# A change to a kernel

A Trainium2 kernel in raw Bass. Each change is traced through the code before it is run; then its result is given, and at the end why.

## The inputs

The reference program's inputs, by name, type and shape:

~~~text
x: float32 [3125, 256]
src: int32 [53125]
dst: int32 [53125]
edge_attr_10: float32 [53125, 10]
edge_attr_4: float32 [53125, 4]
edge_weight: float32 [53125]
L0_gnn_w_00_0: float32 [64, 64]
L0_gnn_w_11_0: float32 [64, 64]
L0_gnn_w_01_1: float32 [64, 64]
L0_gnn_w_10_1: float32 [64, 64]
L0_gnn_fc_w1: float32 [10, 64]
L0_gnn_fc_w2: float32 [64, 1]
L1_gnn_W1: float32 [512, 512]
L1_gnn_b1: float32 [512]
L1_gnn_W2: float32 [512, 256]
L1_gnn_b2: float32 [256]
L2_gnn_W: float32 [256, 256]
L2_gnn_att_src: float32 [8, 32]
L2_gnn_att_dst: float32 [8, 32]
L2_gnn_bias: float32 [256]
L2_gnn_ln_gamma: float32 [256]
L2_gnn_ln_beta: float32 [256]
L3_gnn_epsilon: float32 [1, 1]
L3_gnn_w1: float32 [512, 256]
L3_gnn_b1: float32 [512]
L3_gnn_g1: float32 [512]
L3_gnn_beta1: float32 [512]
L3_gnn_w2: float32 [256, 512]
L3_gnn_b2: float32 [256]
L3_gnn_g2: float32 [256]
L3_gnn_beta2: float32 [256]
~~~

## The kernel

This version passes the check below. Parts that the changes do not touch are left out, as marked.

~~~python
from contextlib import ExitStack
import numpy as np
import concourse.bass as bass
import concourse.mybir as mybir
F32 = mybir.dt.float32
I32 = mybir.dt.int32
ALU = mybir.AluOpType
ACT = mybir.ActivationFunctionType
AX = mybir.AxisListType
DVE_ONLY = (mybir.EngineType.DVE,)
PE_ONLY = (mybir.EngineType.PE,)
SP_ONLY = (mybir.EngineType.SP,)
P = 128
N, D = 3125, 256
E = 53125
NW = -(-N // P)
LAST = N - (NW - 1) * P
U = 8
NT = 440
assert NT % U == 0 and NT * P >= E + NW * (P - 1)
ER = 125
EC = E // ER
MUL = 64
HID = 512
HEADS, CH = 8, 32
# ... lines 26 to 29 left out
REC = 7
SRC, DST, EWT, COEF = 0, 1, 2, 3
# ... lines 32 to 38 left out
def wait_at_least(eng, sem, value):
    if not isinstance(value, int) or value > 0:
        eng.wait_ge(sem, value)
def wait_alone(eng, sem, value, waited):
    if not isinstance(value, int) or value > 0:
        eng.wait_ge(sem, value)
        eng.sem_inc(waited, 1)
# ... lines 46 to 62 left out
def lagged(n, lag):
    return not isinstance(n, int) or n >= lag
class Chain:
    def __init__(self, eng, sem, at=0):
        self.eng, self.sem, self.at = eng, sem, at
    def link(self, ins):
        ins.then_inc(self.sem, 1)
        self.at = self.at + 1
        self.eng.wait_ge(self.sem, self.at)
def one(ap):
    return ap.rearrange("p a f -> p (a f)")
def gnn_kernel(nc, x, src, dst, attr10, attr4, ew, w00, w11, w01, w10, fc1, fc2, W1, b1, W2, b2,
               gW, att_s, att_d, gbias, ggam, gbet, eps3, w1, b31, g1, be1, w2, b32, g2, be2, out):
    with ExitStack() as ctx:
        def sb(name, shape, dt=F32):
            return ctx.enter_context(nc.sbuf_tensor(name, shape, dt))
        def sem(name):
            return ctx.enter_context(nc.semaphore(name))
# ... lines 81 to 83 left out
        tab2 = nc.dram_tensor("tab2", (N, D + HEADS), F32, kind="Internal").ap()
# ... lines 85 to 87 left out
        accf = sb("acc", [P, NW * HID + 8 * HID])
        acc0 = accf[:, 0:NW * ACCW].rearrange("p (w f) -> p w f", f=ACCW)
        acc = accf[:, 0:NW * HID].rearrange("p (w f) -> p w f", f=HID)
        wbig = accf[:, NW * HID:]
        big = sb("big", [P, NW * HID])
        ring = sb("ring", [P, U, HID])
        rec = sb("rec", [P, NT, REC])
        wp = sb("wp", [P, NT + 1])
        w128 = wp[:, 1:]
        plan = sb("plan", [P, NT + 2 * U], I32)
        first = plan[0:1, 0:NT]
        win = plan[32:33, :]
# ... lines 100 to 103 left out
        oh = sb("oh", [P, U, P])
        ohk = sb("ohk", [P, 2, 4, P])
        stage = sb("stage", [P, 2, ACCW])
        turned = sb("turned", [P, 2, A0])
        ident = sb("ident", [P, P])
        iota_n = sb("iota_n", [P, P])
# ... lines 110 to 118 left out
        wts = sb("wts", [P, 5 * D + 16])
        rows = ring[:, 2:5, :].rearrange("p u f -> p (u f)")
        ps = ctx.enter_context(nc.psum_tensor("ps", [P, 8, 512], F32))
# ... lines 122 to 143 left out
        cnt = accf[0:ER, o:o + NW + 1]; o += NW + 1
# ... lines 145 to 162 left out
        waited = sem("waited")
        s_in = sem("a_inputs"); s_fc = sem("a_radial_weights"); s_set = sem("a_set"); s_w0 = sem("l0_weights")
        s_p = sem("a_pool"); s_blk = sem("b_block"); s_blkT = sem("b_turned"); s_cpT = sem("b_turned_kept")
# ... lines 166 to 394 left out
        s_g = [sem(f"gathered_{u}") for u in range(U)]
# ... lines 396 to 399 left out
        def gather_rows(pool, table, width, s_free, pas, g0, s_rec=None):
# ... lines 401 to 414 left out
        def window_values(eng_only, n, lag):
            _, v = nc.values_load_multi_w_load_instructions(
                win[0:1, bass.ds(n + (U - lag), U)], engines=eng_only, min_val=0, max_val=NW - 1,
                skip_runtime_bounds_check_because="the plan clamps the window")
# ... lines 419 to 425 left out
        s_rec, s_co, s_c0, s_oh, s_o0, s_ohk, s_mm, s_acc = sems(
            "e0", "records", "coef", "coef0", "onehot", "scaled0", "scaled", "products", "added")
        pas = 0
        g0 = 16 * (NT // U) * pas
        ohc = big[:, 0:4 * 4 * P].rearrange("p (b k n) -> p b k n", b=4, k=4)
        with nc.Block() as block:
            @block.sync
            def _(sp):
                with sp.Fori(0, NT // U) as it:
                    _, v = nc.values_load_multi_w_load_instructions(
                        first[0:1, bass.ds(it * U, U)], engines=SP_ONLY, min_val=0, max_val=E,
                        skip_runtime_bounds_check_because="the plan clamps the first edge")
# ... lines 438 to 459 left out
            def _(dve):
                state = {}
                def add(m, u):
                    dve.wait_ge(s_mm, m + 1)
                    wait_at_least(dve, s_acc, m)
                    a = one(acc0[:, bass.ds(state["w"][(u + 3) % U], 1), 0:A0 + 1])
                    p = ps[:, 2 * (u % 4):2 * (u % 4) + 2, :].rearrange("p b f -> p (b f)")[:, 0:A0 + 1]
                    dve.tensor_tensor(a, a, p, ALU.add).then_inc(s_acc, 1)
# ... lines 468 to 503 left out
        s_cp, s_tp, s_tk, s_mm, s_x, s_deg = sems("p0", "sums_kept", "turned", "turned_kept", "products", "added", "degree")
# ... lines 505 to 507 left out
                def step(w, u, i):
                    wait_at_least(act, s_tp, w - 1)
                    act.activation(stage[:, u, 0:A0], one(acc0[:, bass.ds(w, 1), 0:A0]), ACT.Copy).then_inc(s_cp, 1)
# ... lines 511 to 552 left out
        s_wd, s_h, s_t, s_tk, s_mm, s_uk, s_vk, s_st = sems(
# ... lines 554 to 562 left out
                def step(w, u, i):
                    sp.wait_ge(s_uk, w + 1)
                    store_rows(sp, tab1, w, ring[:, u, :], s_st[u])
# ... lines 566 to 577 left out
                def step(w, u, i):
                    dve.wait_ge(s_t, w + 1)
                    wait_at_least(dve, s_mm, w - 1)
                    dve.tensor_copy(turned[:, u, 0:D], ps[:, u, 0:D]).then_inc(s_tk, 1)
                    dve.wait_ge(s_mm, w + 1)
                    dve.tensor_tensor(one(V[:, bass.ds(w, 1), :]), ps[:, 4 + u, :], b1r, ALU.add).then_inc(s_vk, 1)
# ... lines 584 to 592 left out
                def step(w, u, i):
                    wait_at_least(act, s_t, w - 1)
                    act.activation(stage[:, u, 0:D], one(xs[:, bass.ds(w, 1), :]), ACT.Relu,
                                   bias=nbias[:, bass.ds(w, 1)], scale=rstd[:, bass.ds(w, 1)]).then_inc(s_h, 1)
                    if not isinstance(w, int) or w >= 1:
                        keep(w - 1, 1 - u, i - 1 + u)
# ... lines 599 to 621 left out
        s_oh, s_t, s_tk, s_x, s_za, s_z, s_q, s_acc = sems(
            "e1", "onehot", "turned", "turned_kept", "expanded", "hidden_sum", "hidden",
            "products", "added")
        pas = 1
        g0 = 16 * (NT // U) * pas
        with nc.Block() as block:
# ... lines 628 to 636 left out
                def step(n, u, it):
                    act.wait_ge(s_t, n + 1)
                    wait_at_least(act, s_x, n - 1)
                    act.activation(ohk[:, u % 2, 0, :], ps[:, u % 2, 0:P], ACT.Copy).then_inc(s_tk, 1)
                    if lagged(n, 1):
                        relu(n - 1, (u - 1) % U)
# ... lines 643 to 645 left out
            def _(dve):
                state = {}
# ... lines 648 to 652 left out
                def add(m, u):
                    dve.wait_ge(s_q, m + 1)
                    wait_at_least(dve, s_acc, m)
                    a = one(acc[:, bass.ds(state["w"][(u + 3) % U], 1), 0:HID])
                    dve.tensor_tensor(a, a, ps[:, 4 + u % 2, :], ALU.add).then_inc(s_acc, 1)
# ... lines 658 to 673 left out
            def _(pe):
                state = {}
# ... lines 676 to 695 left out
        s_cp, s_tp, s_tk, s_mm, s_t1, s_x = sems("p1", "sums_kept", "turned", "turned_kept", "products", "biased", "added")
        with nc.Block() as block:
# ... lines 698 to 703 left out
                def step(w, u, i):
                    wait_at_least(act, s_tp, w - 1)
                    act.activation(stage[:, u, 0:HID], one(acc[:, bass.ds(w, 1), 0:HID]), ACT.Copy).then_inc(s_cp, 1)
                over_windows(act, step)
            @block.tensor
            def _(pe):
                def step(w, u, i):
# ... lines 711 to 716 left out
                    wait_at_least(pe, s_t1, w - 1)
# ... lines 718 to 720 left out
                    last.then_inc(s_mm, 1)
                over_windows(pe, step)
            @block.vector
            def _(dve):
                dve.wait_ge(s_w, 64)
                def step(w, u, i):
                    dve.wait_ge(s_tp, w + 1)
                    wait_at_least(dve, s_mm, w - 1)
                    dve.tensor_copy(turned[:, u, 0:HID], ps[:, u, :]).then_inc(s_tk, 1)
                    dve.wait_ge(s_mm, w + 1)
                    dve.scalar_tensor_tensor(ring[:, 0, 0:D], b2r, deg[:, bass.ds(w, 1)], ps[:, 4 + u, 0:D],
                                             ALU.mult, ALU.add).then_inc(s_t1, 1)
                    dve.wait_ge(s_t1, w + 1)
                    xw = one(xs[:, bass.ds(w, 1), :])
                    dve.scalar_tensor_tensor(xw, ring[:, 0, 0:D], rdeg[:, bass.ds(w, 1)], xw,
                                             ALU.mult, ALU.add).then_inc(s_x, 1)
                over_windows(dve, step)
                dve.wait_ge(s_x, NW)
        GA = D + 2 * HEADS
        gWa = wts[:, 0:2 * GA].rearrange("p (k f) -> p k f", k=2)
        attr_ = rows[:, 0:2 * D].rearrange("p (s f) -> p s f", s=2)
        h2 = big[:, 0:NW * GA].rearrange("p (w f) -> p w f", f=GA)
        fin = sb("fin", [P, NW, HEADS])
        sm = sb("sm", [P, NW, HEADS])
        nm = 2
        s_wa, s_ch, s_h, s_t, s_tk, s_mm, s_vk, s_st = sems(
            "n2", "scores_weights", "chain", "rows", "turned", "turned_kept", "products",
            "rows_kept", "stored")
        with nc.Block() as block:
# ... lines 750 to 754 left out
                def step(w, u, i):
                    sp.wait_ge(s_vk, w + 1)
                    store_rows(sp, tab2, w, one(h2[:, bass.ds(w, 1), 0:D + HEADS]), s_st)
                    store_rows(sp, tab2a, w, one(h2[:, bass.ds(w, 1), D:D + HEADS]), s_st)
# ... lines 759 to 761 left out
            def _(dve):
# ... lines 763 to 771 left out
                def step(w, u, i):
                    dve.wait_ge(s_t, w + 1)
                    wait_at_least(dve, s_mm, w - 1)
                    dve.tensor_copy(turned[:, u, 0:D], ps[:, u, 0:D]).then_inc(s_tk, 1)
                    dve.wait_ge(s_mm, w + 1)
                    dve.tensor_copy(one(h2[:, bass.ds(w, 1), :]), ps[:, 2 + u, 0:GA]).then_inc(s_vk, 1)
# ... lines 778 to 780 left out
            def _(act):
                norm_root(act, nm)
                def step(w, u, i):
                    wait_at_least(act, s_t, w - 1)
                    act.activation(stage[:, u, 0:D], one(xs[:, bass.ds(w, 1), :]), ACT.Relu,
                                   bias=nbias[:, bass.ds(w, 1)], scale=rstd[:, bass.ds(w, 1)]).then_inc(s_h, 1)
                over_windows(act, step)
            @block.gpsimd
            def _(pool):
                accumulate_clear(pool, s_clr, D + HEADS, 2)
            @block.tensor
            def _(pe):
                pe.wait_ge(s_wa, 1)
                def step(w, u, i):
                    pe.wait_ge(s_h, w + 1)
                    wait_at_least(pe, s_tk, w - 1)
                    for k in range(2):
                        last = nc.tensor.transpose(ps[:, u, P * k:P * (k + 1)], stage[:, u, P * k:P * (k + 1)], ident[:, :])
                    last.then_inc(s_t, 1)
                    pe.wait_ge(s_tk, w + 1)
                    wait_at_least(pe, s_vk, w - 1)
                    for k in range(2):
                        last = nc.tensor.matmul(ps[:, 2 + u, 0:GA], turned[:, u, P * k:P * (k + 1)], gWa[:, k, :],
                                                start=(k == 0), stop=(k == 1))
                    last.then_inc(s_mm, 1)
                over_windows(pe, step)
# ... lines 807 to 820 stand in the diff
        lst = small[0:TH, o + 3 * P:o + 4 * P]
# ... lines 822 to 953 stand in the diff
                    ch.link(dve.tensor_tensor(lst[:, 0:P - 1], dT[:, 1:P], dT[:, 0:P - 1], ALU.not_equal))
# ... lines 955 to 1070 stand in the diff
        def heads(ap):
            return ap.rearrange("p w (h c) -> p w h c", c=CH)
        def per_head(ap):
            return ap.rearrange("p w (h o) -> p w h o", o=1).to_broadcast([P, NW, HEADS, CH])
        o2 = acc[:, :, 0:D]
        s_ch, s_s, s_p, s_n = sems("p2", "chain", "self_exponent", "self_weight", "normed")
        with nc.Block() as block:
            @block.sync
            def _(sp):
                for row, src_ in ((gb, gbias), (gg, ggam), (gB, gbet)):
                    sp.dma_start(row, bcast_row(src_, D)).then_inc(s_w, 16)
                sp.wait_ge(s_w, 160)
            @block.scalar
            def _(act):
                act.wait_ge(s_s, 1)
                act.activation(sm[:, :, :], sm[:, :, :], ACT.Exp).then_inc(s_p, 1)
                norm_root(act, 3)
                with act.Fori(0, NW) as w:
                    ow = one(o2[:, bass.ds(w, 1), :])
                    act.activation(ow, ow, ACT.Identity, bias=nbias[:, bass.ds(w, 1)],
                                   scale=rstd[:, bass.ds(w, 1)]).then_inc(s_n, 1)
            @block.vector
            def _(dve):
                ch = Chain(dve, s_ch)
                ch.link(dve.tensor_tensor(sm[:, :, :], h2[:, :, D:D + HEADS], h2[:, :, D + HEADS:GA], ALU.add))
                ch.link(dve.scalar_tensor_tensor(sm[:, :, :], sm[:, :, :], SLOPE, sm[:, :, :], ALU.mult, ALU.max))
                dve.tensor_tensor(sm[:, :, :], sm[:, :, :], fin[:, :, :], ALU.subtract).then_inc(s_s, 1)
                dve.wait_ge(s_p, 1)
                den = acc[:, :, GQ:GQ + HEADS]
                ch.link(dve.tensor_tensor(den, acc[:, :, D:GQ], sm[:, :, :], ALU.add))
# ... lines 1101 to 1119 left out
        with nc.Block() as block:
            @block.sync
            def _(sp):
                sp.dma_start(w1n, w1.rearrange("(r p) f -> p r f", p=P)).then_inc(s_w, 16)
                sp.dma_start(w2n, w2.rearrange("(r p) f -> p r f", p=P)).then_inc(s_w, 16)
                sp.dma_start(epsn[:, :], eps3.to_broadcast([P, 1])).then_inc(s_w, 16)
# ... lines 1126 to 1135 left out
                    dve.wait_ge(s_t, 2 * g + 2)
                    dve.tensor_copy(w2T[:, 2 * g:2 * g + 2, :].rearrange("p k f -> p (k f)"), ps[:, 2 * g + 1, :]).then_inc(s_tk, 1)
                dve.wait_ge(s_tk, 4)
            @block.tensor
            def _(pe):
                pe.wait_ge(s_w, 208)
                for g in range(2):
                    for r in range(4):
                        last = nc.tensor.transpose(ps[:, 2 * g, P * r:P * (r + 1)], w1n[:, r, P * g:P * (g + 1)], ident[:, :])
                    last.then_inc(s_t, 1)
                    for k in range(2):
                        for r in range(2):
                            c = P * (2 * g + k)
                            last = nc.tensor.transpose(ps[:, 2 * g + 1, D * k + P * r:D * k + P * (r + 1)],
                                                       w2n[:, r, c:c + P], ident[:, :])
                    last.then_inc(s_t, 1)
            @block.scalar
            def _(act):
                norm_root(act, nm)
                with act.Fori(0, NW) as w:
                    act.activation(one(hn[:, bass.ds(w, 1), :]), one(xs[:, bass.ds(w, 1), :]), ACT.Relu,
                                   bias=nbias[:, bass.ds(w, 1)], scale=rstd[:, bass.ds(w, 1)]).then_inc(s_h, 1)
            @block.gpsimd
            def _(pool):
                accumulate_clear(pool, s_clr, D, 3)
        ew8 = dl
        s_oh, s_q, s_acc, s_ew = sems("e3", "onehot", "products", "added", "weights")
        pas = 2
        g0 = 16 * (NT // U * 2 + NG // 2 + 1)
        with nc.Block() as block:
            @block.gpsimd
            def _(pool):
                gather_rows(pool, tab3, D, s_acc, pas, g0)
            @block.vector
            def _(dve):
                state = {}
                def add(m, u):
                    dve.wait_ge(s_q, m + 1)
                    wait_at_least(dve, s_acc, m)
                    a = one(acc[:, bass.ds(state["w"][(u + 2) % U], 1), 0:D])
                    dve.tensor_tensor(a, a, ps[:, u % 2, 0:D], ALU.add).then_inc(s_acc, 1)
                def step(n, u, it):
                    if u == 0:
                        wait_at_least(dve, s_oh, n)
                        dve.tensor_copy(co[:, :, 0], rec[:, bass.ds(n, U), EWT])
                        local_dst(dve, n, it, pas, s_oh, n)
                        state["w"] = window_values(DVE_ONLY, n, 2)
                    wait_at_least(dve, s_q, n + 1 - U)
                    dve.tensor_scalar(oh[:, u, :], iota_n[:, :], dl[:, u:u + 1], co[:, u, 0:1],
                                      ALU.is_equal, ALU.mult).then_inc(s_oh, 1)
                    if lagged(n, 2):
                        add(n - 2, (u - 2) % U)
                over_tiles(dve, step)
                state["w"] = window_values(DVE_ONLY, NT, 2)
                for k in (2, 1):
                    add(NT - k, U - k)
            @block.tensor
            def _(pe):
                def step(n, u, it):
                    pe.wait_ge(s_oh, n + 1)
                    pe.wait_ge(s_g[u], g0 + 16 + it * 16)
                    wait_at_least(pe, s_acc, n - 1)
                    nc.tensor.matmul(ps[:, u % 2, 0:D], oh[:, u, :], ring[:, u, 0:D], start=True, stop=True).then_inc(s_q, 1)
# ... lines 1199 to 1201 left out
        s_g0, s_t, s_tk, s_mm, s_y = sems("p3", "combined", "turned", "turned_kept", "products", "biased")
        with nc.Block() as block:
            @block.sync
            def _(sp):
                for row, src_ in ((r0, b31), (r1, g1), (r2, be1)):
                    sp.dma_start(row, bcast_row(src_, HID)).then_inc(s_w, 16)
                sp.wait_ge(s_w, 256)
            @block.vector
            def _(dve):
                def biased(w, u):
                    dve.wait_ge(s_mm, w + 1)
# ... lines 1213 to 1216 left out
                def step(w, u, i):
                    wait_at_least(dve, s_t, w - 1)
                    dve.scalar_tensor_tensor(stage[:, u, 0:D], one(hn[:, bass.ds(w, 1), :]), epsn[:, 0:1],
                                             one(acc[:, bass.ds(w, 1), 0:D]), ALU.mult, ALU.add).then_inc(s_g0, 1)
                    if lagged(w, 1):
                        biased(w - 1, 1 - u)
# ... lines 1223 to 1227 left out
            def _(act):
                def step(w, u, i):
                    act.wait_ge(s_t, w + 1)
                    wait_at_least(act, s_mm, w - 1)
                    act.activation(turned[:, u, 0:D], ps[:, u, 0:D], ACT.Copy).then_inc(s_tk, 1)
# ... lines 1233 to 1235 left out
            def _(pe):
                def step(w, u, i):
# ... lines 1238 to 1247 left out
                    last.then_inc(s_mm, 1)
# ... lines 1249 to 1251 left out
        s_n, s_ga, s_be, s_r, s_t, s_tk, s_mm, s_y = sems(
            "q3", "normed", "scaled", "shifted", "relu", "turned", "turned_kept", "products", "biased")
        with nc.Block() as block:
            @block.sync
            def _(sp):
                for row, src_ in ((c0, b32), (c1, g2), (c2, be2)):
                    sp.dma_start(row, bcast_row(src_, D)).then_inc(s_w, 16)
                sp.wait_ge(s_w, 304)
            @block.scalar
            def _(act):
                def norm(w, u):
                    wait_at_least(act, s_t, w - 1)
                    act.activation(stage[:, u, 0:HID], one(y1[:, bass.ds(w, 1), :]), ACT.Identity,
                                   bias=nbias[:, bass.ds(w, 1)], scale=rstd[:, bass.ds(w, 1)]).then_inc(s_n, 1)
# ... lines 1266 to 1268 left out
                def step(w, u, i):
                    norm(w, u)
                    if lagged(w, 1):
                        relu(w - 1, 1 - u)
# ... lines 1273 to 1276 left out
            def _(dve):
                def turn(w, u):
                    dve.wait_ge(s_t, w + 1)
                    wait_at_least(dve, s_mm, w - 1)
                    dve.tensor_copy(turned[:, u, 0:HID], ps[:, u, :]).then_inc(s_tk, 1)
# ... lines 1282 to 1304 left out
            def _(pe):
                def turn(w, u):
                    pe.wait_ge(s_r, w + 1)
                    wait_at_least(pe, s_tk, w - 1)
                    for k in range(4):
                        last = nc.tensor.transpose(ps[:, u, P * k:P * (k + 1)], stage[:, u, P * k:P * (k + 1)], ident[:, :])
                    last.then_inc(s_t, 1)
# ... lines 1312 to 1318 left out
                def step(w, u, i):
                    turn(w, u)
                    if lagged(w, 1):
                        products(w - 1, 1 - u)
# ... lines 1323 to 1325 left out
        with nc.Block() as block:
            @block.scalar
            def _(act):
                with act.Fori(0, NW) as w:
                    yw = one(y2[:, bass.ds(w, 1), :])
                    act.activation(yw, yw, ACT.Identity, bias=nbias[:, bass.ds(w, 1)],
                                   scale=rstd[:, bass.ds(w, 1)]).then_inc(s_n, 1)
# ... lines 1333 to 1346 left out
                def step(w, u, i):
                    sp.wait_ge(s_o, w + 1)
                    store_rows(sp, out, w, one(xs[:, bass.ds(w, 1), :]), s_out)
# ... lines 1350 to 1357 left out
def kernel(**inputs):
# ... lines 1359 to 1362 left out
    for name in _INS:
        a = np.ascontiguousarray(inputs[name])
        arrays[f"in_{name}"] = a
        args.append(nc.dram_tensor(f"in_{name}", a.shape, mybir.dt.from_np(a.dtype), kind="ExternalInput").ap())
# ... lines 1367 to 1370 left out
~~~

## The check

Each version is built for the chip and then run in the instruction-level simulator with its race detector on. The run must end, and the outputs must be finite and agree with the reference within bounds. A version can fail by a data race, a semaphore race, a deadlock, NaN or inf, wrong values, a read of memory that it has not written, or a refusal by the build. The simulator fills memory that was never written with NaN and refuses most reads of bytes that still belong to an earlier tile.

## Change 1, to the kernel above

~~~diff
--- before.py
+++ after.py
@@ -807,14 +807,18 @@
         GQ = D + HEADS
         TH = U * HEADS
         NG = NT // U
-        assert NG % 2 == 1
-        ring2 = (ring[:, :, :], wbig.rearrange("p (u f) -> p u f", u=U))
-        oh2 = (oh[:, :, :], turned[:, :, :].rearrange("p a f -> p (a f)")[:, 0:U * P].rearrange("p (u n) -> p u n", u=U))
+        B3 = 3
+        assert NG % B3 == 1
+        spare = big[:, NW * GA:]
+        ring2, oh2 = [], []
+        for k, home in enumerate((ring.rearrange("p u f -> p (u f)"), wbig, spare)):
+            ring2.append(home[:, 0:U * GQ].rearrange("p (u f) -> p u f", u=U))
+            oh2.append(spare[:, U * GQ + k * U * P:U * GQ + (k + 1) * U * P].rearrange("p (u n) -> p u n", u=U))
+        as2 = [wts[:, k * TH:(k + 1) * TH] for k in range(B3)]
         oht = ohk[:, :, :, :].rearrange("p a b n -> p (a b) n")
         small = stage[:, :, :].rearrange("p a f -> p (a f)")
-        as2 = (small[:, 0:TH], small[:, TH:2 * TH])
-        dlx = small[:, 2 * TH:3 * TH]
-        o = 3 * TH
+        dlx = small[:, 0:TH]
+        o = TH
         tT = small[0:TH, o:o + 2 * P]
         aT, dT = tT[:, 0:P], tT[:, P:2 * P]
         rst = small[0:TH, o + 2 * P:o + 3 * P]
@@ -822,132 +826,135 @@
         run = small[0:TH, o + 4 * P:o + 5 * P]
         fl = small[:, o + 5 * P:o + 5 * P + 2 * TH]
         assert o + 5 * P + 2 * TH <= 2 * ACCW
-        idx2 = sb("idx2", [P, 2, U], I32)
-        dl2 = sb("dl2", [P, 2, U])
+        idx2 = sb("idx2", [P, B3, U], I32)
+        dl2 = sb("dl2", [P, B3, U])
         mt = sb("mt", [P, HEADS, U])
         run0 = sb("run0", [P, HEADS, U + 1])
-        m9 = sb("m9", [P, 2, HEADS, U + 1])
+        m9 = sb("m9", [P, B3, HEADS, U + 1])
         kb = sb("kb", [P, U])
-        sa = sb("sa", [P, 2, U + 1, 2 * HEADS])
+        sa = sb("sa", [P, B3, U + 1, 2 * HEADS])
         sself = sb("sself", [P, U, HEADS])
         ex = sb("ex", [P, TH])
-        rr = sb("rr", [P, 2, TH])
+        rr = sb("rr", [P, B3, TH])
         tmp = sb("tmp", [P, GQ])
-        (s_idx2, s_dl2, s_dx, s_oh, s_as, s_t1, s_t1k, s_ch, s_fl, s_t2, s_t2k, s_mm, s_ch2, s_self, s_adk, s_sh, s_r,
+        (s_idx2, s_dl2, s_dx, s_oh, s_as, s_t1, s_t1k, s_ch, s_fl, s_t2, s_t2k, s_mm, s_ch2, s_self, s_sh, s_r,
          s_t4, s_t4k, s_x, s_ex, s_p, s_msg, s_sc, s_q, s_acc, s_set, s_kb, s_fin) = sems(
             "e2", "sources", "local", "dst_by_head", "onehots", "scores", "turned", "turned_kept", "chain", "last",
-            "turned_back", "back_kept", "maxima", "chain2", "self", "dst_scores", "shift", "scale", "onehots_turned",
+            "turned_back", "back_kept", "maxima", "chain2", "self", "shift", "scale", "onehots_turned",
             "onehots_turned_kept", "expanded", "exponent", "weights", "message", "scaled", "products", "added", "set",
-            "restart", "last_shift")
-        s_g2 = [s_g, [sem(f"e2_gathered_{u}") for u in range(U)]]
-        base2 = (16 * (NT // U) * 2, 0)
+            "exponent_chain", "last_shift")
+        s_g2 = [sem(f"e2_gathered_{k}") for k in range(B3)]
         C2 = 13
         def over_groups(eng, step):
-            step(0, 0, 1)
-            step(1, 1, 1)
-            step(2, 0, 2)
-            with eng.Fori(2, NG // 2 + 1) as i:
-                step(i * 2 - 1, 1, i)
-                step(i * 2, 0, i + 1)
+            for g in range(B3):
+                step(g, g, 1)
+            with eng.Fori(1, NG // B3) as i:
+                for b in range(B3):
+                    step(i * B3 + b, b, i + 1)
+            for g in range(NG - 1, NG + 2):
+                step(g, g % B3, g // B3 + 1)
+        def has_a(g):
+            return not isinstance(g, int) or g < NG
+        def has_b(g):
+            return not isinstance(g, int) or 1 <= g <= NG
+        def windows_of(eng_type, n):
+            return nc.values_load_multi_w_load_instructions(
+                win[0:1, bass.ds(n + U, U)], engines=(eng_type,), min_val=0, max_val=NW - 1,
+                skip_runtime_bounds_check_because="the plan clamps the window")[1]
         with nc.Block() as block:
             @block.gpsimd
             def _(pool):
-                def step(g, par, cnt):
-                    if lagged(g, 2):
-                        wait_alone(pool, s_as, g - 1, waited)
-                    pool.tensor_copy(idx2[:, par, :], rec[:, bass.ds(g * U, U), SRC]).then_inc(s_idx2, 1)
+                def step(g, b, cnt):
+                    if not has_a(g):
+                        return
+                    if lagged(g, B3):
+                        wait_alone(pool, s_as, g - 2, waited)
+                    pool.tensor_copy(idx2[:, b, :], rec[:, bass.ds(g * U, U), SRC]).then_inc(s_idx2, 1)
                     wait_alone(pool, s_idx2, g + 1, waited)
                     for u in range(U):
-                        if lagged(g, 2):
-                            wait_alone(pool, s_q, (g - 2) * U + u + 1, waited)
-                        pool.indirect_dma_start(ring2[par][:, u, 0:GQ], None, tab2,
-                                                bass.IndirectOffsetOnAxis(idx2[:, par, u:u + 1], 0)).then_inc(s_g2[par][u], 16)
+                        if lagged(g, B3):
+                            wait_alone(pool, s_q, (g - B3) * U + u + 1, waited)
+                        pool.indirect_dma_start(ring2[b][:, u, :], None, tab2,
+                                                bass.IndirectOffsetOnAxis(idx2[:, b, u:u + 1], 0)).then_inc(s_g2[b], 16)
                 over_groups(pool, step)
             @block.scalar
             def _(act):
                 act.wait_ge(s_set, 2)
-                def step(g, par, cnt):
-                    v = nc.values_load_multi_w_load_instructions(
-                        win[0:1, bass.ds(g * U + U, U)], engines=(mybir.EngineType.Activation,), min_val=0, max_val=NW - 1,
-                        skip_runtime_bounds_check_because="the plan clamps the window")[1]
-                    wait_at_least(act, s_sh, g)
-                    wait_at_least(act, s_x, g - 1)
-                    for u in range(U):
-                        act.activation(sself[:, u, :], one(h2[:, bass.ds(v[u], 1), D:D + HEADS]), ACT.Copy)
-                        last = act.activation(sa[:, par, u + 1, HEADS:], one(h2[:, bass.ds(v[u], 1), D + HEADS:GA]), ACT.Copy)
-                    last.then_inc(s_self, 1)
-                    for u in range(U):
-                        act.wait_ge(s_g2[par][u], cnt * 16 + base2[par])
-                    wait_at_least(act, s_ex, g - 1)
-                    act.activation(as2[par].rearrange("p (u h) -> p u h", u=U), ring2[par][:, :, D:GQ], ACT.Copy).then_inc(s_as, 1)
-                    act.wait_ge(s_t1, g + 1)
-                    wait_at_least(act, s_fl, g)
-                    act.activation(tT, ps[0:TH, 0, 0:2 * P], ACT.Copy).then_inc(s_t1k, 1)
-                    for h in range(2):
-                        act.wait_ge(s_t4, 2 * g + h + 1)
-                        if not h:
-                            wait_at_least(act, s_x, g)
-                        act.activation(oht[:, 4 * h:4 * h + 4, :].rearrange("p b n -> p (b n)"), ps[:, 2 + h, :],
-                                       ACT.Copy).then_inc(s_t4k, 1)
-                    act.wait_ge(s_t2, g + 1)
-                    wait_at_least(act, s_mm, g)
-                    act.activation(fl.rearrange("p (u s h) -> p s u h", s=2, h=HEADS),
-                                   ps[:, 1, 0:2 * TH].rearrange("p (s u h) -> p s u h", s=2, h=HEADS),
-                                   ACT.Copy).then_inc(s_t2k, 1)
-                    act.wait_ge(s_sh, g + 1)
-                    for u in range(U):
-                        wait_at_least(act, s_fin, g * U + u)
-                        act.activation(one(fin[:, bass.ds(v[u], 1), :]), sa[:, par, u + 1, 0:HEADS], ACT.Copy).then_inc(s_fin, 1)
-                    act.activation(rr[:, par, :], rr[:, par, :], ACT.Exp).then_inc(s_r, 1)
-                    act.wait_ge(s_ex, g + 1)
-                    act.activation(ring2[par][:, :, D:GQ], ex[:, :].rearrange("p (u h) -> p u h", u=U), ACT.Exp).then_inc(s_p, 1)
+                def step(g, b, cnt):
+                    k, bk = g - 1, (b - 1) % B3
+                    if has_b(g):
+                        act.wait_ge(s_sh, k + 1)
+                        act.activation(rr[:, bk, :], rr[:, bk, :], ACT.Exp).then_inc(s_r, 1)
+                    if has_a(g):
+                        act.wait_ge(s_g2[b], cnt * (16 * U))
+                        wait_at_least(act, s_ex, g - 2)
+                        act.activation(as2[b].rearrange("p (u h) -> p u h", u=U), ring2[b][:, :, D:GQ], ACT.Copy).then_inc(s_as, 1)
+                    if has_b(g):
+                        act.wait_ge(s_ex, k + 1)
+                        act.activation(ring2[bk][:, :, D:GQ], ex[:, :].rearrange("p (u h) -> p u h", u=U), ACT.Exp).then_inc(s_p, 1)
+                    if has_a(g):
+                        act.wait_ge(s_t1, g + 1)
+                        wait_at_least(act, s_fl, g)
+                        act.activation(tT, ps[0:TH, 0, 0:2 * P], ACT.Copy).then_inc(s_t1k, 1)
+                        for h in range(2):
+                            act.wait_ge(s_t4, 2 * g + h + 1)
+                            if not h:
+                                wait_at_least(act, s_x, g)
+                            act.activation(oht[:, 4 * h:4 * h + 4, :].rearrange("p b n -> p (b n)"), ps[:, 2 + h, :],
+                                           ACT.Copy).then_inc(s_t4k, 1)
+                        act.wait_ge(s_t2, g + 1)
+                        wait_at_least(act, s_mm, g)
+                        act.activation(fl.rearrange("p (u s h) -> p s u h", s=2, h=HEADS),
+                                       ps[:, 1, 0:2 * TH].rearrange("p (s u h) -> p s u h", s=2, h=HEADS),
+                                       ACT.Copy).then_inc(s_t2k, 1)
+                        v = windows_of(mybir.EngineType.Activation, g * U)
+                        wait_at_least(act, s_x, g - 2)
+                        for u in range(U):
+                            act.activation(sself[:, u, :], one(h2[:, bass.ds(v[u], 1), D:D + HEADS]), ACT.Copy)
+                            last = act.activation(sa[:, b, u + 1, HEADS:], one(h2[:, bass.ds(v[u], 1), D + HEADS:GA]), ACT.Copy)
+                        last.then_inc(s_self, 1)
+                    if has_b(g):
+                        v = windows_of(mybir.EngineType.Activation, k * U)
+                        for u in range(U):
+                            wait_at_least(act, s_fin, k * U + u)
+                            act.activation(one(fin[:, bass.ds(v[u], 1), :]), sa[:, bk, u + 1, 0:HEADS], ACT.Copy).then_inc(s_fin, 1)
                 over_groups(act, step)
             @block.vector
             def _(dve):
                 state = {}
-                def scaled(m, par, u):
+                def scaled(m, b, u):
                     wait_at_least(dve, s_acc, m)
-                    r8 = rr[:, par, HEADS * u:HEADS * (u + 1)].rearrange("p (h o) -> p h o", o=1)
+                    r = rr[:, b, HEADS * u:HEADS * (u + 1)]
+                    r8 = r.rearrange("p (h o) -> p h o", o=1)
                     a = one(acc[:, bass.ds(state["w"][u], 1), 0:GQ])
                     dve.tensor_tensor(tmp[:, 0:D].rearrange("p (h c) -> p h c", c=CH), a[:, 0:D].rearrange("p (h c) -> p h c", c=CH),
                                       r8.to_broadcast([P, HEADS, CH]), ALU.mult)
-                    dve.tensor_tensor(tmp[:, D:GQ], a[:, D:GQ], rr[:, par, HEADS * u:HEADS * (u + 1)], ALU.mult).then_inc(s_sc, 1)
-                def message(m, par, u):
-                    row = ring2[par][:, u, 0:D].rearrange("p (h c) -> p h c", c=CH)
-                    p = ring2[par][:, u, D:GQ].rearrange("p (h o) -> p h o", o=1).to_broadcast([P, HEADS, CH])
+                    dve.tensor_tensor(tmp[:, D:GQ], a[:, D:GQ], r, ALU.mult).then_inc(s_sc, 1)
+                def message(b, u):
+                    row = ring2[b][:, u, 0:D].rearrange("p (h c) -> p h c", c=CH)
+                    p = ring2[b][:, u, D:GQ].rearrange("p (h o) -> p h o", o=1).to_broadcast([P, HEADS, CH])
                     dve.tensor_tensor(row, row, p, ALU.mult).then_inc(s_msg, 1)
                 def add(m, u):
                     dve.wait_ge(s_q, m + 1)
                     dve.wait_ge(s_sc, m + 1)
-                    a = one(acc[:, bass.ds(state["w"][u + 1], 1), 0:GQ])
+                    a = one(acc[:, bass.ds(state["w"][u], 1), 0:GQ])
                     dve.tensor_tensor(a, tmp[:, :], ps[:, 6 + u % 2, 0:GQ], ALU.add).then_inc(s_acc, 1)
-                def sum_two(g, par, us):
-                    n = g * U
-                    if us[0] == 0:
-                        dve.wait_ge(s_p, g + 1)
-                        dve.wait_ge(s_r, g + 1)
-                        state["w"] = nc.values_load_multi_w_load_instructions(
-                            win[0:1, bass.ds(n + (U - 1), U + 1)], engines=DVE_ONLY, min_val=0, max_val=NW - 1,
-                            skip_runtime_bounds_check_because="the plan clamps the window")[1]
-                        message(n, par, 0)
-                    for u in us:
-                        scaled(n + u, par, u)
-                        if u + 1 < U:
-                            message(n + u + 1, par, u + 1)
-                        add(n + u, u)
-                def prepare(g, par):
-                    wait_at_least(dve, s_oh, g)
-                    dve.tensor_tensor(dl2[:, par, :], rec[:, bass.ds(g * U, U), DST], w128[:, bass.ds(g * U, U)],
+                def destinations(g, b):
+                    wait_at_least(dve, s_oh, g - 2)
+                    dve.tensor_tensor(dl2[:, b, :], rec[:, bass.ds(g * U, U), DST], w128[:, bass.ds(g * U, U)],
                                       ALU.subtract).then_inc(s_dl2, 1)
                     dve.wait_ge(s_dl2, g + 1)
                     wait_at_least(dve, s_t1, g)
                     dve.tensor_copy(dlx.rearrange("p (u h) -> p u h", u=U),
-                                    dl2[:, par, :].rearrange("p (u o) -> p u o", o=1).to_broadcast([P, U, HEADS])).then_inc(s_dx, 1)
-                    wait_at_least(dve, s_q, (g - 1) * U)
-                    for u in range(U):
-                        last = dve.tensor_scalar(oh2[par][:, u, :], iota_n[:, :], dl2[:, par, u:u + 1], None, ALU.is_equal)
-                    last.then_inc(s_oh, 1)
-                def running(g, par):
+                                    dl2[:, b, :].rearrange("p (u o) -> p u o", o=1).to_broadcast([P, U, HEADS])).then_inc(s_dx, 1)
+                def onehots(g, b, us):
+                    if us[0] == 0 and lagged(g, B3):
+                        dve.wait_ge(s_q, (g - 2) * U)
+                    for u in us:
+                        last = dve.tensor_scalar(oh2[b][:, u, :], iota_n[:, :], dl2[:, b, u:u + 1], None, ALU.is_equal)
+                    if us[-1] == U - 1:
+                        last.then_inc(s_oh, 1)
+                def running(g):
                     dve.wait_ge(s_t1k, g + 1)
                     wait_at_least(dve, s_t2, g)
                     ch = Chain(dve, s_ch, at=g * 3)
@@ -955,116 +962,149 @@
                     ch.link(dve.tensor_scalar(rst[:, 1:P], lst[:, 0:P - 1], -BIG, None, ALU.mult))
                     ch.link(dve.tensor_tensor_scan(run, rst, aT, -BIG, ALU.add, ALU.max))
                     dve.tensor_tensor(run, run, lst, ALU.mult).then_inc(s_fl, 1)
-                def shifts(g, par):
-                    ch = Chain(dve, s_ch2, at=g * C2)
-                    n = g * U
+                def beginnings(k):
+                    n = k * U
+                    wait_at_least(dve, s_sh, k)
+                    ch = state["ch"] = Chain(dve, s_ch2, at=k * C2)
                     ch.link(dve.tensor_tensor(kb[:, :], wp[:, bass.ds(n + 1, U)], wp[:, bass.ds(n, U)], ALU.is_equal))
                     ch.link(dve.tensor_scalar(kb[:, :], kb[:, :], BIG, -BIG, ALU.mult, ALU.add))
                     ch.link(dve.tensor_copy(run0[:, :, 1:], kb[:, :].rearrange("p (o u) -> p o u", o=1).to_broadcast([P, HEADS, U])))
-                    dve.wait_ge(s_mm, g + 1)
+                def shifts(k, b):
+                    ch = state["ch"]
+                    before = (b - 1) % B3
+                    dve.wait_ge(s_mm, k + 1)
                     p4 = ps[:, 4, 0:2 * TH].rearrange("p (u s h) -> p h u s", s=2, h=HEADS)
                     ch.link(dve.tensor_scalar(mt[:, :, :], p4[:, :, :, 1], BIG, -BIG, ALU.mult, ALU.add))
                     ch.link(dve.tensor_tensor(mt[:, :, :], mt[:, :, :], p4[:, :, :, 0], ALU.add))
-                    dve.wait_ge(s_self, g + 1)
-                    m = m9[:, par, :, :]
+                    dve.wait_ge(s_self, k + 1)
+                    m = m9[:, b, :, :]
                     ch.link(dve.tensor_tensor(m[:, :, 1:], mt[:, :, :], sself[:, :, :].rearrange("p u h -> p h u"), ALU.max))
-                    ch.link(dve.tensor_copy(m[:, :, 0:1], m9[:, 1 - par, :, U:U + 1]))
+                    ch.link(dve.tensor_copy(m[:, :, 0:1], m9[:, before, :, U:U + 1]))
                     ch.link(dve.tensor_tensor_scan(m.rearrange("p h u -> p (h u)"), run0[:, :, :].rearrange("p h u -> p (h u)"),
                                                    m.rearrange("p h u -> p (h u)"), -BIG, ALU.add, ALU.max))
-                    s9 = sa[:, par, :, :]
+                    s9 = sa[:, b, :, :]
                     ch.link(dve.tensor_tensor(mt[:, :, :], m[:, :, 1:], s9[:, 1:, HEADS:].rearrange("p u h -> p h u"), ALU.add))
+                    wait_at_least(dve, s_fin, (k - 2) * U)
                     ch.link(dve.scalar_tensor_tensor(s9[:, 1:, 0:HEADS].rearrange("p u h -> p h u"), mt[:, :, :], SLOPE, mt[:, :, :],
                                                      ALU.mult, ALU.max))
-                    ch.link(dve.tensor_copy(s9[:, 0, 0:HEADS], sa[:, 1 - par, U, 0:HEADS]))
-                    r = rr[:, par, :].rearrange("p (u h) -> p u h", u=U)
+                    ch.link(dve.tensor_copy(s9[:, 0, 0:HEADS], sa[:, before, U, 0:HEADS]))
+                    r = rr[:, b, :].rearrange("p (u h) -> p u h", u=U)
                     ch.link(dve.tensor_tensor(r, s9[:, 0:U, 0:HEADS], s9[:, 1:, 0:HEADS], ALU.subtract))
                     ch.link(dve.tensor_scalar(r, r, 0.0, None, ALU.min))
                     dve.tensor_tensor(r, r, kb[:, :].rearrange("p (u o) -> p u o", o=1).to_broadcast([P, U, HEADS]),
                                       ALU.add).then_inc(s_sh, 1)
-                def exponents(g, par):
-                    dve.wait_ge(s_x, g + 1)
+                def exponents(k, b):
+                    dve.wait_ge(s_x, k + 1)
                     x4 = ps[:, 5, 0:2 * TH].rearrange("p (u s h) -> p u s h", s=2, h=HEADS)
                     e = ex[:, :].rearrange("p (u h) -> p u h", u=U)
-                    wait_at_least(dve, s_p, g)
-                    ch = Chain(dve, s_kb, at=g * 3)
-                    ch.link(dve.tensor_tensor(e, x4[:, :, 1, :], as2[par].rearrange("p (u h) -> p u h", u=U), ALU.add))
+                    wait_at_least(dve, s_p, k)
+                    ch = Chain(dve, s_kb, at=k * 3)
+                    ch.link(dve.tensor_tensor(e, x4[:, :, 1, :], as2[b].rearrange("p (u h) -> p u h", u=U), ALU.add))
                     ch.link(dve.scalar_tensor_tensor(e, e, SLOPE, e, ALU.mult, ALU.max))
                     ch.link(dve.tensor_tensor(e, e, x4[:, :, 0, :], ALU.subtract))
                     dve.tensor_scalar(e, e, 0.0, None, ALU.min).then_inc(s_ex, 1)
                 dve.memset(rst[:, 0:1], -BIG)
                 dve.memset(run0[:, :, 0:1], -BIG)
-                dve.memset(m9[:, 1, :, :], 0.0)
-                dve.memset(sa[:, 1, U, 0:HEADS], 0.0)
+                dve.memset(m9[:, B3 - 1, :, :], 0.0)
+                dve.memset(sa[:, B3 - 1, U, 0:HEADS], 0.0)
                 dve.memset(lst[:, P - 1:P], 1.0)
                 dve.tensor_tensor(fin[:, :, :], h2[:, :, D:D + HEADS], h2[:, :, D + HEADS:GA], ALU.add).then_inc(s_set, 1)
                 dve.wait_ge(s_set, 1)
                 dve.scalar_tensor_tensor(fin[:, :, :], fin[:, :, :], SLOPE, fin[:, :, :], ALU.mult, ALU.max).then_inc(s_set, 1)
                 dve.wait_ge(s_set, 2)
-                def step(g, par, cnt):
-                    before = lagged(g, 1)
-                    if before:
-                        sum_two(g - 1, 1 - par, (0, 1))
-                    prepare(g, par)
-                    if before:
-                        sum_two(g - 1, 1 - par, (2, 3))
-                    running(g, par)
-                    if before:
-                        sum_two(g - 1, 1 - par, (4, 5))
-                    shifts(g, par)
-                    if before:
-                        sum_two(g - 1, 1 - par, (6, 7))
-                    exponents(g, par)
+                def chunk(g, b, u):
+                    k, bk = g - 1, (b - 1) % B3
+                    if u == 0:
+                        if has_a(g):
+                            destinations(g, b)
+                        if has_b(g):
+                            beginnings(k)
+                    elif u == 1 and has_b(g):
+                        shifts(k, bk)
+                    elif u == 2 and has_a(g):
+                        onehots(g, b, range(0, 4))
+                    elif u == 3 and has_a(g):
+                        onehots(g, b, range(4, U))
+                    elif u == 4 and has_b(g):
+                        exponents(k, bk)
+                    elif u == 5 and has_a(g):
+                        running(g)
+                def step(g, b, cnt):
+                    summed = lagged(g, 2)
+                    n, bn = (g - 2) * U, (b - 2) % B3
+                    if summed:
+                        dve.wait_ge(s_p, g - 1)
+                        dve.wait_ge(s_r, g - 1)
+                        state["w"] = windows_of(mybir.EngineType.DVE, n)
+                        message(bn, 0)
+                        message(bn, 1)
+                    for u in range(U):
+                        if summed:
+                            scaled(n + u, bn, u)
+                            if u + 2 < U:
+                                message(bn, u + 2)
+                        chunk(g, b, u)
+                        if summed:
+                            add(n + u, u)
                 over_groups(dve, step)
-                sum_two(NG - 1, 0, tuple(range(U)))
             @block.tensor
             def _(pe):
-                def sums(g, par, us):
+                def product(n, b, u):
+                    pe.wait_ge(s_msg, n + u + 1)
+                    wait_at_least(pe, s_acc, n + u - 1)
+                    nc.tensor.matmul(ps[:, 6 + u % 2, 0:GQ], oh2[b][:, u, :], ring2[b][:, u, :],
+                                     start=True, stop=True).then_inc(s_q, 1)
+                def maxima(b, us):
                     for u in us:
-                        n = g * U + u
-                        pe.wait_ge(s_msg, n + 1)
-                        wait_at_least(pe, s_acc, n - 1)
-                        nc.tensor.matmul(ps[:, 6 + u % 2, 0:GQ], oh2[par][:, u, :], ring2[par][:, u, 0:GQ],
-                                         start=True, stop=True).then_inc(s_q, 1)
-                def step(g, par, cnt):
-                    before = lagged(g, 1)
-                    if before:
-                        sums(g - 1, 1 - par, (0, 1))
-                    pe.wait_ge(s_as, g + 1)
-                    wait_alone(pe, s_dx, g + 1, waited)
-                    wait_alone(pe, s_t1k, g, waited)
-                    nc.tensor.transpose(ps[0:TH, 0, 0:P], as2[par], ident[:, :])
-                    nc.tensor.transpose(ps[0:TH, 0, P:2 * P], dlx, ident[:, :]).then_inc(s_t1, 1)
-                    pe.wait_ge(s_oh, g + 1)
-                    wait_at_least(pe, s_t4k, g * 2)
-                    for h in range(2):
-                        for u in range(4 * h, 4 * h + 4):
-                            last = nc.tensor.transpose(ps[:, 2 + h, P * (u % 4):P * (u % 4 + 1)], oh2[par][:, u, :], ident[:, :])
-                        last.then_inc(s_t4, 1)
-                    if before:
-                        sums(g - 1, 1 - par, (2, 3))
-                    pe.wait_ge(s_fl, g + 1)
-                    wait_alone(pe, s_t2k, g, waited)
-                    nc.tensor.transpose(ps[:, 1, 0:TH], run, ident[0:TH, 0:TH])
-                    nc.tensor.transpose(ps[:, 1, TH:2 * TH], lst, ident[0:TH, 0:TH]).then_inc(s_t2, 1)
-                    pe.wait_ge(s_t2k, g + 1)
-                    wait_at_least(pe, s_sh, g)
+                        last = nc.tensor.matmul(ps[:, 4, 16 * u:16 * u + 16], oh2[b][:, u, :], fl[:, 16 * u:16 * u + 16],
+                                                start=True, stop=True)
+                    return last
+                def expand(b, us):
+                    for u in us:
+                        last = nc.tensor.matmul(ps[:, 5, 16 * u:16 * u + 16], oht[:, u, :], sa[:, b, u + 1, :],
+                                                start=True, stop=True)
+                    return last
+                def turn(b, h):
+                    for u in range(4 * h, 4 * h + 4):
+                        last = nc.tensor.transpose(ps[:, 2 + h, P * (u % 4):P * (u % 4 + 1)], oh2[b][:, u, :], ident[:, :])
+                    last.then_inc(s_t4, 1)
+                def chunk(g, b, u):
+                    k, bk = g - 1, (b - 1) % B3
+                    if u == 0 and has_b(g):
+                        maxima(bk, range(4, U)).then_inc(s_mm, 1)
+                    elif u == 2 and has_b(g):
+                        pe.wait_ge(s_sh, k + 1)
+                        pe.wait_ge(s_t4k, 2 * k + 2)
+                        wait_at_least(pe, s_ex, k)
+                        expand(bk, range(0, 4))
+                    elif u == 3 and has_b(g):
+                        expand(bk, range(4, U)).then_inc(s_x, 1)
+                    elif u == 4 and has_a(g):
+                        pe.wait_ge(s_as, g + 1)
+                        wait_alone(pe, s_dx, g + 1, waited)
+                        wait_alone(pe, s_t1k, g, waited)
+                        nc.tensor.transpose(ps[0:TH, 0, 0:P], as2[b], ident[:, :])
+                        nc.tensor.transpose(ps[0:TH, 0, P:2 * P], dlx, ident[:, :]).then_inc(s_t1, 1)
+                        pe.wait_ge(s_oh, g + 1)
+                        wait_at_least(pe, s_t4k, g * 2)
+                        turn(b, 0)
+                    elif u == 5 and has_a(g):
+                        turn(b, 1)
+                    elif u == 6 and has_a(g):
+                        pe.wait_ge(s_fl, g + 1)
+                        wait_alone(pe, s_t2k, g, waited)
+                        nc.tensor.transpose(ps[:, 1, 0:TH], run, ident[0:TH, 0:TH])
+                        nc.tensor.transpose(ps[:, 1, TH:2 * TH], lst, ident[0:TH, 0:TH]).then_inc(s_t2, 1)
+                    elif u == 7 and has_a(g):
+                        pe.wait_ge(s_t2k, g + 1)
+                        wait_at_least(pe, s_sh, g)
+                        maxima(b, range(0, 4))
+                def step(g, b, cnt):
                     for u in range(U):
-                        last = nc.tensor.matmul(ps[:, 4, 16 * u:16 * u + 16], oh2[par][:, u, :], fl[:, 16 * u:16 * u + 16],
-                                                start=True, stop=True)
-                    last.then_inc(s_mm, 1)
-                    if before:
-                        sums(g - 1, 1 - par, (4, 5))
-                    pe.wait_ge(s_sh, g + 1)
-                    pe.wait_ge(s_t4k, 2 * g + 2)
-                    wait_at_least(pe, s_ex, g)
-                    for u in range(U):
-                        last = nc.tensor.matmul(ps[:, 5, 16 * u:16 * u + 16], oht[:, u, :], sa[:, par, u + 1, :],
-                                                start=True, stop=True)
-                    last.then_inc(s_x, 1)
-                    if before:
-                        sums(g - 1, 1 - par, (6, 7))
+                        if lagged(g, 2):
+                            product((g - 2) * U, (b - 2) % B3, u)
+                        chunk(g, b, u)
                 over_groups(pe, step)
-                sums(NG - 1, 0, range(U))
         gb, gg, gB = (rows[:, D * k:D * (k + 1)] for k in range(3))
         def over_w(row, n=D):
             return row.rearrange("p (o f) -> p o f", o=1).to_broadcast([P, NW, n])
~~~

### Trace

1. The diff, in order.
- Buffers: three instead of two (`B3 = 3`). `ring2` lies in `ring`, `wbig` and `big[:, NW * GA:]`; `oh2` lies in that spare; `as2` lies in `wts`. `small` is packed again.
- `idx2`, `dl2`, `m9`, `sa`, `rr` get B3 copies. `s_adk` goes. `s_g2` becomes three new semaphores instead of `s_g` plus eight. `base2` goes.
- `over_groups` now runs 57 steps. `has_a`, `has_b` and `windows_of` are new.
- Pool: gathers of group g go to buffer b, all eight on `s_g2[b]`.
- ACT: part A for g, part B for g-1.
- DVE: sums of g-2 are woven with chunks of g and g-1.
- PE: products of g-2, chunks of g and g-1, banks 0 to 7. The old trailing sums are removed.

2. Spaces. NW = 25, GQ = 264, GA = 272, NG = 55, and 55 % 3 = 1, so the assertion holds. `spare` has 12800 - 6800 = 6000 floats. Buffer 2 takes 0..2112, and the one-hots take 2112..5184. `ring` and `wbig` hold 4096 each against 2112. `as2` ends at 192 of 1296 in `wts`. `gWa` is read in the previous block only, on the printed lines. The new names do not overlap one another.

3. Names. The left side of the semaphore tuple has 16 + 12 = 28 entries; the strings after "e2" number 9 + 8 + 9 + 2 = 28. These agree. Eight semaphores leave for three. The chain constant C2 = 13 equals 3 links in `beginnings` plus 10 in `shifts`; `exponents` has 3 links for `k * 3`.

4. Loop. Steps 0, 1, 2 have cnt 1. `Fori(1, 18)` covers groups 3 to 53, with cnt i + 1. The tail is 54, 55, 56 on buffers 0, 1, 2, with cnt 19 for g = 54. Part A stops after 54, part B runs k = 0..54, and sums run groups 0..54. Each group is handled once.

5. Does one semaphore for eight gathers admit a partial pass? ACT waits `cnt * (16 * U)`, so 128 for g = 0, the total of everything issued into it. Group 3's gathers follow `wait_alone(pool, s_as, g - 2, waited)` = 1, which comes after ACT passed its wait for group 0. The Trainium skill's page "DMA: Bandwidth & Descriptors" warns that in-flight DMAs sharing a semaphore can fill each other's count; here only the full sum is awaited, so nothing can stand in for a missing one.

6. Is a gather buffer overwritten early? The gather of g row u waits `s_q >= (g-3)*U+u+1`; for g = 3, u = 0 that is 1, the product that read the row. `message` waits `s_p >= g-1`, and ACT's `s_p` comes after its gather wait. `oh2[b]` waits `s_q >= (g-2)*U`, all of group g-3. The maxima and turns of that group lie earlier on PE, whose matmuls complete in program order by the TensorE page of the Trainium skill. These close.

7. Are the small buffers safe?
- `as2[b]`: ACT waits `s_ex >= g-2`, the last reading of g-3.
- `sself`: ACT has waited `s_sh >= g` at the top of the step, so `shifts(g-1)` has read it.
- `sa[b]` second half: `s_x >= g-2`. First half: `s_fin >= (k-2)*U`.
- `kb`, `run0`: `beginnings` waits `s_sh >= k`.
- `fl`: ACT waits `s_mm >= g`; `maxima` is split over u = 7 and the next u = 0, with the increment at the end.
- `m9[B3 - 1]` and `sa[B3 - 1, U]` are set by memset before k = 0 reads them as `before` = 2.

8. PSUM. Bank 4 writes wait `s_sh >= g`; bank 5 waits `s_ex >= k`; banks 2 and 3 wait `s_t4k >= 2g`; bank 0 waits `s_t1k`; bank 1 waits `s_t2k`; banks 6 and 7 wait `s_acc >= n+u-1`. Each reader waits on the producing increment. No unordered pair appears.

9. Can the interleaving inside e2 lock up? In step g = 10, DVE u = 1 needs `s_mm` = 10 from PE u = 0, and PE product 0 needs message 0, already issued. PE u = 2 needs `s_sh` = 10 from DVE u = 1. DVE u = 4 needs `s_x` = 10 from PE u = 3. PE u = 4 needs `s_as` = 11, whose ACT wait is on gathers freed by group 7's products in step 9, and `s_oh` = 11 from DVE u = 3. DVE u = 5 needs `s_t1k` from ACT, after `s_ex` from DVE u = 4 and `s_t1` from PE u = 4. PE u = 6 needs `s_fl` from DVE u = 5. PE u = 7 needs `s_t2k`, which ACT gives after `s_t4` from PE u = 4, 5. No cycle. In step 56 only sums remain.

10. Who relied on `s_g` being incremented in this block? The old list was `s_g2 = [s_g, [...]]` with `base2 = (16 * (NT // U) * 2, 0)`: each `s_g[u]` stood at 16 * 110 = 1760 on entry, and the 28 even groups took it to 16 * 138 = 2208. The new `s_g2 = [sem(f"e2_gathered_{k}") for k in range(B3)]` leaves `s_g` at 1760.

11. The later pass over the edges is untouched by any hunk: `g0 = 16 * (NT // U * 2 + NG // 2 + 1)` = 16 * (110 + 27 + 1) = 2208. PE there runs `pe.wait_ge(s_g[u], g0 + 16 + it * 16)`. For n = 0, u = 0 this asks 2224. `gather_rows(pool, tab3, D, s_acc, pas, g0)` adds 16 per use of a slot; its body is left out. The passing kernel reaches exactly 2208 + 16 on the first use, so from 1760 the first use gives 1776.

12. Can later gathers make up 448? That needs 28 more uses of slot 0. The call passes `s_acc` as the free semaphore for an eight-slot ring. `s_acc` rises only in DVE `add`, after `s_q >= m + 1`, which only the blocked PE matmul increments. Even with no such wait, all 55 uses end at 1760 + 880 = 2640, while the last trip's wait asks 2208 + 16 * 55 = 3088. The total can never be met, whatever the hidden body's waits are.

13. Forecast. The new block e2 itself traces clean: its riskiest access, the shared gather semaphore, is held by the full-sum wait. The certain fault is the stale base `g0` in the e3 pass: PE waits for 2224 on a semaphore left 448 short, DVE waits on PE's `s_q`, and the block never ends. A hang is expected on every schedule.

Verdict before the run: it deadlocks (chance of passing: 2 in 100).

### Result

The version deadlocked.

~~~text
DeadlockException: Deadlock detected!
simulate(): machine quiescent with 9 timeline(s) still parked — deadlock:
  Core 0: PL waits for an instruction of its own.
  The program has branches, so an instruction said to be still to come may never run.
  Core 0: PL is stuck at I-8578 (EventSemaphore, just before kernel.py:407): gathered_0 (Sem127) is 1760 and must be >= 2208. PL I-8585 (DMACopy, kernel.py:410) would add 16, but comes 5 instructions after this wait, on the same engine; 1 more instruction would add to it.
  Core 0: DVE is stuck at I-10281 (FusedRegOps, just before kernel.py:1216): e3_products (Sem224) is 0 and must be >= 1. PE I-9016 (Matmult, kernel.py:1238) would add 1, but PE is stuck at it; 15 more instructions would add to it.
  Core 0: PE is stuck at I-9016 (Matmult, kernel.py:1238): gathered_0 (Sem127) is 1760 and must be >= 2224. PL I-8585 (DMACopy, kernel.py:410) would add 16, but comes 5 instructions after I-8578, where PL is stuck; 1 more instruction would add to it.
  Core 0: SP is stuck at I-9117 (EventSemaphore, just before kernel.py:1247): barrier_Pool_Activation_PE_DVE_SP_release (Sem97) is 0 and must be >= 1. PL I-9120 (EventSemaphore) would add 4, but comes 79 instructions after I-8578, where PL is stuck; 3 more instructions would add to it.
  Core 0: ACT is stuck at I-9111 (EventSemaphore, just before kernel.py:1272): barrier_Pool_Activation_PE_DVE_SP_release (Sem97) is 0 and must be >= 1. PL I-9120 (EventSemaphore) would add 4, but comes 79 instructions after I-8578, where PL is stuck; 3 more instructions would add to it.
~~~

## Trying a fix

Steps 10 and 11 found it. Pool is parked on `gathered_0` at 1760, asking 2208, the stale `g0` of the last edge pass; PE asks 2224 there. DVE, at `e3_products`, waits on PE. The base must count two passes only, since `s_g2` no longer raises `s_g`.

~~~diff
--- before.py
+++ after.py
@@ -1202,5 +1202,5 @@
         s_oh, s_q, s_acc, s_ew = sems("e3", "onehot", "products", "added", "weights")
         pas = 2
-        g0 = 16 * (NT // U * 2 + NG // 2 + 1)
+        g0 = 16 * (NT // U) * pas
         with nc.Block() as block:
             @block.gpsimd
~~~

With `pas = 2` the base becomes 16 * 55 * 2 = 1760, the value the message shows on `gathered_0`. The other seven slots likewise get one gather per trip, so PE's first wait asks 1776, met by the first gather. The form matches the two earlier passes. The risk is a second fault that the hang hid: a race in the three-buffer block, or the left-out body of `gather_rows` treating `pas` and `g0` in a way tied to the old count. Chance of passing: 77 in 100.

The patched version passed the check.

The pass confirms that the base was the one fault the check stopped at, and that the three-buffer block runs through; the patched version was not run on a chip. The patch cures the fault: it adds no wait and gives up no part of the change. That all eight slots get one gather per trip was a guess at the left-out body of `gather_rows`, which the pass supports. The printed lines show no other stale base.

## Why change 1 failed

The rule comes from the code: a base that a block adds into its absolute semaphore targets must equal the count that the semaphore holds when the block begins. With a base that is too high the waits may never pass, and with one that is too low they may pass early. Earlier, the term `NG // 2 + 1` held because the 28 even groups gathered on `s_g`. A chip would hang too, since no instruction that can still run supplies the missing count; the Trainium skill's page on debugging hangs names unsatisfiable semaphore waits as a cause.

The trace in hindsight. The forecast of a deadlock was right, and steps 10 to 12 decided it. Step 11's "from 1760 the first use gives 1776" is false for this version: Pool waits for 2208 before that copy, so `gathered_0` stays at 1760. Step 13's 448 is the shortfall to the old base 2208, which is Pool's target; PE's own distance is 2224 - 1760 = 464. Step 12 spoke of the left-out `gather_rows` body, but bounded it soundly with 2640 against 3088. The result settles that e2 ends and that slot 0 of `s_g` enters e3 at 1760. The patched version passes with the e2 block unchanged.

To carry over. When a change alters how much a block increments a semaphore that is shared across blocks, recompute every later absolute base for it, including those in blocks the diff does not touch.
